# A change to a kernel

A Trainium2 kernel in raw Bass. Each change is traced through the code before it is run; then its result is given, and at the end why.

## The inputs

From the reference program:

~~~python
kernel_name = 'mk_sandwich_d2_jaxref_r8_893c63'
~~~

The reference program's inputs, by name, type and shape:

~~~text
L0_attn_x: float32 [4, 512, 256]
L0_attn_A_log: float32 [256, 16]
L0_attn_D: float32 [256]
L0_attn_W_xproj: float32 [96, 256]
L0_attn_W_dt: float32 [256, 64]
L0_attn_b_dt: float32 [256]
L0_ffn_gamma: float32 [256]
L0_ffn_beta: float32 [256]
L0_ffn_weight: float32 [256, 256]
L0_ffn_bias: float32 [256]
L0_ffn_alpha: float32 [256]
L1_attn_W_delta: float32 [256, 128]
L1_attn_W_dt: float32 [128, 256]
L1_attn_b_dt: float32 [256]
L1_attn_W_B: float32 [256, 16]
L1_attn_W_C: float32 [256, 16]
L1_attn_A_log: float32 [256, 16]
L1_attn_D: float32 [256]
L1_ffn_gate_w: float32 [16, 256]
L1_ffn_w1: float32 [16, 176, 256]
L1_ffn_w2: float32 [16, 256, 176]
L1_ffn_w3: float32 [16, 176, 256]
L1_ffn_sw1: float32 [352, 256]
L1_ffn_sw2: float32 [256, 352]
L1_ffn_sw3: float32 [352, 256]
~~~

## The kernel

This version passes the check below. Parts that the changes do not touch are left out, as marked.

~~~python
import concourse.bass as bass
from concourse import mybir
from contextlib import ExitStack
F32 = mybir.dt.float32
BF16 = mybir.dt.bfloat16
U32 = mybir.dt.uint32
ALU = mybir.AluOpType
ACT = mybir.ActivationFunctionType
AX = mybir.AxisListType
P = 128
D = 256
H = D // P
BATCH, SEQ = 4, 512
T = BATCH * SEQ
C = T // P
CQ = 4
Q = C // CQ
N = 16
RANK = (64, 128)
E = 16
ES = 18
INTER = 176
IR = INTER - P
SR = 2 * INTER - 2 * P
EPS = 1e-5
UNITS = N * H
STEPS = BATCH * N
STATE_RING, ABAR_RING, CREP_RING, V_RING, B_RING = 8, 4, 4, 4, 4
TILES = 2 * T // P + E - 1
LOADS = 4
# ... lines 31 to 37 stand in the diff
    ctx = ExitStack()
    with ctx:
        def sb(name, shape, dt=F32):
            return ctx.enter_context(nc.sbuf_tensor(name, shape, dt))
        def sem(name):
            return ctx.enter_context(nc.semaphore(name))
        X = sb("residual", [P, C, D])
        tok_a = sb("tok_a", [P, C, D])
        feat_a = sb("feat_a", [P, H, T])
# ... lines 47 to 50 left out
        w2a = arena[:, 0:ES * D].rearrange("p (e d) -> p e d", e=ES)
        w2b = arena[:, ES * D:2 * ES * D].rearrange("p (e d) -> p e d", e=ES)
        w2_last = arena[0:SR, (ES + E) * D:(ES + E + 1) * D]
# ... lines 54 to 62 left out
        f_moe = rings[:, 0:C * D].rearrange("p (c d) -> p c d", c=C)
# ... lines 64 to 67 left out
        w13_sb = sb("w13_sb", [P, H, ES, 2 * INTER])
        ident = sb("ident", [P, P])
# ... lines 70 to 122 left out
        tile_ef = sb("tile_ef", [P, TILES])
        tile_e = sb("tile_e", [P, TILES], U32)
        y_k = [tok_a, w13_sb[:, 0].rearrange("p e i -> p (e i)")[:, 0:C * D].rearrange("p (c d) -> p c d", c=C)]
        st6 = sb("st6", [P, C, 6])
        mom = sb("mom", [P, C, 2])
# ... lines 128 to 134 stand in the diff
        top2 = sb("top2", [P, C, 2])
        silu = sb("silu", [P, 2, INTER])
        gated = sb("gated", [P, 2, 2 * INTER])
        gatedT = sb("gatedT", [P, 2, 4, P])
        early = w13_sb[:, :, :, :].rearrange("p h e i -> p (h e i)")
        f_tok = [early[:, 0:C * D].rearrange("p (c d) -> p c d", c=C),
                 rings[:, ring_end:ring_end + C * D].rearrange("p (c d) -> p c d", c=C)]
        a_signT = early[:, C * D:3 * C * D // 2].bitcast(BF16).rearrange("p (h t) -> p h t", h=H)
        w_buf = early[:, 2 * C * D:3 * C * D].rearrange("p (h t) -> p h t", h=H)
        bank = [ctx.enter_context(nc.psum_tensor(f"bank{i}", [P, 512], F32)) for i in range(8)]
# ... lines 145 to 153 stand in the diff
        var_ready, std_ready = sem("var_ready"), sem("std_ready")
        scale_ready = sem("scale_ready")
        norm_ready = sem("norm_ready")
        tr_ready, tr_copied = sem("tr_ready"), sem("tr_copied")
        ytr_ready, ytr_copied = sem("ytr_ready"), sem("ytr_copied")
        ftr_ready, ftr_copied = sem("ftr_ready"), sem("ftr_copied")
        y_normed, r_normed, m_normed, y_added, r_added = (
            sem(n) for n in ("y_normed", "r_normed", "m_normed", "y_added", "r_added"))
        g_normed = sem("g_normed")
        scaled, ftok_ready, ftok_copied = sem("scaled"), sem("ftok_ready"), sem("ftok_copied")
        proj_ready, proj_copied = sem("proj_ready"), sem("proj_copied")
        pre_ready, pre_used = sem("pre_ready"), sem("pre_used")
        exp_ready, w_ready, err_ready, ln_ready = (
            sem(n) for n in ("exp_ready", "w_ready", "err_ready", "ln_ready"))
        dt_ready, u_ready, u0_ready = sem("dt_ready"), sem("u_ready"), sem("u0_ready")
        a_exp_ready, a_ready = sem("a_exp_ready"), sem("a_ready")
        bc_copied, btok_ready, btok_copied = sem("bc_copied"), sem("btok_ready"), sem("btok_copied")
        utr_ready, utr_copied = sem("utr_ready"), sem("utr_copied")
        c_stored = [sem(f"c_stored{q}") for q in range(Q)]
        crep_loaded = [sem(f"crep_loaded{k}") for k in range(CREP_RING)]
        v_ready, v_dve_ready = sem("v_ready"), sem("v_dve_ready")
        abar_ready, b_ready, h_ready, hc_ready = (
            sem(n) for n in ("abar_ready", "b_ready", "h_ready", "hc_ready"))
        state_free = sem("state_free")
        gT_cleared = sem("gT_cleared")
        ysum_free = sem("ysum_free")
        fsign_in, fsign_out, fwT_ready, fwT_copied = (
            sem(n) for n in ("fsign_in", "fsign_out", "fwT_ready", "fwT_copied"))
        ffn_ready = sem("ffn_ready")
        gate_ready, sm_in, sm_out = sem("gate_ready"), sem("sm_in"), sem("sm_out")
        up_ready, silu_ready, gated_ready, gT_ready, gT_copied, moe_ready, moe_copied = (
            sem(n) for n in ("up_ready", "silu_ready", "gated_ready", "gT_ready", "gT_copied", "moe_ready", "moe_copied"))
        onehot_ready, prefix_ready, slots_ready, experts_ready = (
            sem(n) for n in ("onehot_ready", "prefix_ready", "slots_ready", "experts_ready"))
        zeros_ready, sorted_zeroed, sorted_ready = sem("zeros_ready"), sem("sorted_zeroed"), sem("sorted_ready")
        x_loaded = [sem(f"x_loaded{k}") for k in range(LOADS)]
        y_stored = [sem(f"y_stored{k}") for k in range(LOADS)]
        xt_ready, xt_copied, tup_ready, tsilu_ready, tgated_ready, tgT_ready, tgT_copied, ty_ready, ty_copied = (
            sem(n) for n in ("xt_ready", "xt_copied", "tup_ready", "tsilu_ready", "tgated_ready", "tgT_ready",
                             "tgT_copied", "ty_ready", "ty_copied"))
        y_loaded = [sem(f"y_loaded{q}") for q in range(Q)]
        inverse_in, inverse_ready, rows_ready = sem("inverse_in"), sem("inverse_ready"), sem("rows_ready")
        out_ready = sem("out_ready")
# ... lines 197 to 204 stand in the diff
        def y_bank(q, j):
            return ysum_of[0][j] if q == 0 else bank[j]
        def norm_of(name, l):
            return {"y_add": (f_tok[l - 1], f_tok[l - 1], y_normed), "f_norm": (tok_a, X, g_normed),
                    "r_add": (f_tok[0], f_tok[0], r_normed), "m_norm": (f_moe, f_moe, m_normed)}[name]
        block = ctx.enter_context(nc.Block())
        @block.sync
        def _(sp):
            for q in range(Q):
                g = slice(q * CQ, (q + 1) * CQ)
                sp.dma_start(X[:, g, :], x.rearrange("(c p) d -> p c d", p=P)[:, g, :]).then_inc(ld_x[q], 16)
                if q == 0:
                    sp.dma_start(ident[:, :], eye).then_inc(ld_ident, 16)
            for l in range(2):
                for dst, src in ((a_sb[l], a_log[l]), (dskip_sb[l], d_skip[l]), (bdt_sb[l], b_dt[l])):
                    view = src.rearrange("(h p) n -> p h n", p=P) if dst is a_sb[l] else src
                    sp.dma_start(dst[:], view).then_inc(ld_ssm[l], 16)
                sp.dma_start(win_sb[l][:, :, :], w_in[l].rearrange("(h p) r -> p h r", p=P)).then_inc(ld_ssm[l], 16)
                sp.dma_start(wdt_sb[l][:, :], w_dt[l]).then_inc(ld_ssm[l], 16)
            sp.dma_start(fw_sb[:, :, :], weight.rearrange("(h p) d -> p h d", p=P)).then_inc(ld_ffn, 16)
            for dst, src in ((gamma_sb, gamma), (beta_sb, beta), (bias_sb, bias), (alpha_sb, alpha)):
                sp.dma_start(dst[:, :], src).then_inc(ld_ffn, 16)
# ... lines 227 to 231 left out
            def store_c(l):
                for q in range(Q):
                    t = slice(q * SEQ, (q + 1) * SEQ)
                    sp.wait_ge(bc_copied if l else proj_copied, q + 1)
                    sp.dma_start(c_rows[l][:, t], bc_rows[l][N:2 * N, t]).then_inc(c_stored[q], 16)
            def load_c(l, s):
                b, n = s // N, s % N
                if n == 0:
                    sp.wait_ge(c_stored[b], 16 * (l + 1))
                if s >= CREP_RING or l:
                    sp.wait_ge(hc_ready, l * BATCH * UNITS + H * (s + 1 - CREP_RING))
# ... lines 243 to 245 left out
            sp.wait_ge(zeros_ready, 1)
            for s in range(STEPS):
                load_c(0, s)
                lo, hi = s * TILES // STEPS, (s + 1) * TILES // STEPS
                if hi > lo:
                    sp.dma_start(x_tiles[lo:hi].rearrange("t p d -> (t p) d"), zeros[:, :]).then_inc(sorted_zeroed, 16)
            store_c(1)
            for s in range(STEPS):
                load_c(1, s)
                if s == 0:
                    sp.wait_ge(dt_ready, 2 * BATCH * H)
                if s % 2 == 0:
# ... lines 258 to 265 stand in the diff
            for i in range(TILES):
                if i >= LOADS:
                    sp.wait_ge(xt_ready, i - LOADS + 1)
                sp.dma_start(tile_x[:, i % LOADS, :], x_sorted[i * P:(i + 1) * P, :]).then_inc(x_loaded[i % LOADS], 16)
            for k in range(LOADS):
                sp.wait_ge(y_stored[k], 16 * len(range(k, TILES, LOADS)))
            for q in range(Q):
                for k in range(2):
                    first = (TILES + k * C + q * CQ) * P
                    sp.dma_start(y_k[k][:, q * CQ:(q + 1) * CQ, :],
                                 y_tok[first:first + CQ * P, :].rearrange("(c p) d -> p c d", p=P)).then_inc(y_loaded[q], 16)
            for c in range(0, C, 2):
                sp.wait_ge(out_ready, c // 2 + 1)
                sp.dma_start(out.rearrange("(c p) d -> p c d", p=P)[:, c:c + 2, :], X[:, c:c + 2, :]).then_inc(stored, 16)
            sp.wait_ge(stored, 16 * C // 2)
        @block.vector
        def _(dve):
# ... lines 283 to 285 left out
            def done(ins, times=1):
                steps[0] += times
                return ins.then_inc(dve_done, 1)
            def settle():
                dve.wait_ge(dve_done, steps[0])
            def stat(src, q, ready=None, count=0, each=1):
# ... lines 292 to 297 left out
                for c in range(q * CQ, (q + 1) * CQ):
                    ins = dve.bn_aggr(mom[:, c, :], st6[:, c, :])
# ... lines 300 to 310 left out
            def stage(name, q, l):
# ... lines 312 to 345 left out
                elif name == "dt":
# ... lines 347 to 350 left out
                    for h in range(H - 1):
                        dve.wait_ge(dt_ready, k * H + h + 1)
                        dve.tensor_tensor(uT[:, h, t], dtT[:, h, t], feat_a[:, h, t], ALU.mult).then_inc(u0_ready, 1)
# ... lines 354 to 362 left out
                elif name == "f_stat":
                    stat(X, q, y_added, q * CQ)
                elif name == "f_norm":
                    scale(name, q)
                elif name == "f_mm":
                    for h in range(H):
                        dve.wait_ge(ffn_ready, q * H + h + 1)
                        dve.tensor_scalar(feat_a[:, h, t], bank[4 + h][:, :], bias_sb[:, h:h + 1], alpha_sb[:, h:h + 1],
                                          ALU.add, ALU.mult).then_inc(scaled, 1)
                elif name == "r_stat":
# ... lines 373 to 398 stand in the diff
                    if q == 0:
                        dve.wait_ge(ld_gate, 64)
                    for k in range(2):
                        done(dve.tensor_tensor(onehot[k][:, g, :], iota_e.unsqueeze(1).to_broadcast([P, CQ, E]),
# ... lines 403 to 408 stand in the diff
                dve.tensor_scalar(a_sb[l][:, :, :], a_sb[l][:, :, :], -1.0, None, ALU.mult).then_inc(a_ready, 1)
            def b_columns(l):
                dve.wait_ge(btok_ready, l + 1)
                dve.tensor_copy(b_tok[:, :, :], bank[0][:, :].rearrange("p (c k) -> p c k", c=C)[:, :, 0:N])\
                   .then_inc(btok_copied, 1)
            def input_part(l, s):
# ... lines 415 to 418 left out
                dve.tensor_scalar(v_ring[:, s % V_RING, CQ - 1, :], tok_a[:, c, :], b_tok[:, c, n:n + 1], None, ALU.mult)\
                   .then_inc(v_dve_ready, 1)
            def y_out(l, b):
                dve.wait_ge(state_free, l * BATCH * UNITS + (b + 1) * UNITS)
                for h in range(H):
                    t = slice(b * SEQ, (b + 1) * SEQ)
                    dve.scalar_tensor_tensor(yT[:, h, t], feat_a[:, h, t], dskip_sb[l][:, h:h + 1], ysum_of[b % 2][h][:, :],
                                             ALU.mult, ALU.add).then_inc(ysum_free, 1)
            def scan(l):
# ... lines 428 to 434 left out
                for s in range(STEPS):
                    for h in range(H):
# ... lines 437 to 441 left out
                        dve.tensor_tensor_scan(state[:, u % STATE_RING, :], abar[:, u % ABAR_RING, :], bank[u % B_RING][:, :],
                                               0.0, ALU.mult, ALU.add).then_inc(h_ready, 1)
# ... lines 444 to 447 left out
            def ffn_weights():
                dve.wait_ge(ld_ffn, 80)
                for h in range(H):
                    done(dve.bn_stats(st6[:, C - H + h, :], fw_sb[:, h, :]))
                settle()
                for h in range(H):
                    done(dve.bn_aggr(mom[:, C - H + h, :], st6[:, C - H + h, :]))
                settle()
                for h in range(H):
                    ins = dve.tensor_scalar(fw_sb[:, h, :], fw_sb[:, h, :], mom[:, C - H + h, 0:1], None, ALU.subtract)
# ... lines 458 to 463 stand in the diff
            dve.memset(eps2_sb[:, :], EPS * EPS)
            for name, q in in_turn(into_ssm, range(Q)):
                stage(name, q, 0)
            scan(0)
            dve.wait_ge(ld_ident, 16)
            dve.tensor_copy(ident_bf[:, :], ident[:, :]).then_inc(fsign_in, 1)
# ... lines 470 to 485 stand in the diff
            done(dve.tensor_tensor_scan(chunk_end.rearrange("p e c -> p (e c)"), not_first,
                                        chunk_count.rearrange("p e c -> p (e c)"), 0.0, ALU.mult, ALU.add))
            shared_gates(2)
            settle()
            done(dve.tensor_tensor(more_rows, chunk_end[:, :, C - 1:C].to_broadcast([P, E, E]),
                                   iota_rows.unsqueeze(1).to_broadcast([P, E, E]), ALU.is_gt))
            settle()
            done(dve.tensor_reduce(tiles_e[:, :], more_rows, AX.X, ALU.add))
            done(dve.tensor_tensor(chunk_end, chunk_end, chunk_count, ALU.subtract))
            settle()
            done(dve.tensor_tensor_scan(tile_end[:, :], ones[:, 0:E], tiles_e[:, :], 0.0, ALU.mult, ALU.add))
# ... lines 497 to 528 left out
            for k in range(2):
                for part_p, g in inv_p[2 * k:2 * k + 2]:
                    n = g.stop - g.start
                    done(dve.tensor_tensor(part_p, iota_p.unsqueeze(1).to_broadcast([P, n, P]),
                                           slot_row[:, k, g].unsqueeze(2).to_broadcast([P, n, P]), ALU.is_equal))
                shared_gates(2)
                done(dve.tensor_tensor(inv_tile[:, k, :, TILES:], iota_tile.unsqueeze(1).to_broadcast([P, C, TILES]),
                                       slot_tile[:, k, :].unsqueeze(2).to_broadcast([P, C, TILES]), ALU.is_equal))
                settle()
                dve.tensor_tensor(inv_tile[:, k, :, 0:TILES], inv_tile[:, k, :, TILES:],
                                  iota_block[:, k, :].unsqueeze(2).to_broadcast([P, C, TILES]), ALU.mult).then_inc(inverse_in, 1)
                dve.wait_ge(inverse_in, 2 * k + 1)
# ... lines 541 to 546 stand in the diff
                settle()
                done(dve.scalar_tensor_tensor(inv_sb[:, :], work[1][:, 0:TILES], float(P), inv_sb[:, :], ALU.mult, ALU.add))
                done(dve.scalar_tensor_tensor(spare_sb[:, :], work[1][:, 0:TILES], 0.0, spare_sb[:, :], ALU.is_equal, ALU.mult))
                settle()
                dve.tensor_tensor(dest[:, :], inv_sb[:, :], spare_sb[:, :], ALU.add).then_inc(rows_ready, 1)
            done(dve.tensor_scalar(spare_sb[:, :], iota_tile, float(P), row_sb[:, 0:1], ALU.mult, ALU.add))
            shared_gates(2 * INVERSE_AT + 2 - shared_done[0])
            token_rows()
            def tile_in(at, i):
                dve.wait_ge(xt_ready, at(i + 1))
                dve.tensor_copy(tile_xT[:, i % 2].rearrange("p h t -> p (h t)"), work[i % 2][:, 0:D]).then_inc(xt_copied, 1)
            def tile_gate(at, i):
                dve.wait_ge(tsilu_ready, at(i + 1))
                dve.tensor_tensor(gated[:, i % 2, 0:INTER], silu[:, i % 2, :], bank[i % 2][:, INTER:2 * INTER],
                                  ALU.mult).then_inc(tgated_ready, 1)
            def tile_out(at, i):
                if i >= LOADS:
                    dve.wait_ge(y_stored[i % LOADS], at.stored(i))
                dve.wait_ge(ty_ready, at(i + 1))
                dve.tensor_copy(tile_y[:, i % LOADS, :], ysum[i % 2][:, 0:D]).then_inc(ty_copied, 1)
            def tile_step(at, i):
                if i >= 0:
                    tile_gate(at, i)
                if i + 2 < TILES:
# ... lines 571 to 583 stand in the diff
                            if not 0 <= c - q * CQ < CQ:
                                continue
                            if k == 0:
# ... lines 587 to 593 stand in the diff
                    stat(f_moe, q)
                elif name == "m_norm":
                    scale(name, q)
                else:
                    for c in range(q * CQ, (q + 1) * CQ, 2):
                        dve.wait_ge(m_normed, c + 2)
                        dve.tensor_tensor(X[:, c:c + 2, :], X[:, c:c + 2, :], f_moe[:, c:c + 2, :], ALU.add).then_inc(out_ready, 1)
        @block.scalar
        def _(act):
# ... lines 603 to 616 left out
            def stage(name, q, l):
# ... lines 618 to 655 left out
                elif name == "u_turn":
                    for j in range(2):
                        act.wait_ge(utr_ready, k * 2 + j + 1)
                        act.activation(tok_a[:, q * CQ + 2 * j:q * CQ + 2 * j + 2, :],
                                       bank[4 + j][:, :].rearrange("p (c d) -> p c d", c=2), ACT.Copy).then_inc(utr_copied, 1)
                elif name == "y_turn":
                    for j in range(2):
                        act.wait_ge(ytr_ready, ((l - 1) * Q + q) * 2 + j + 1)
                        act.activation(f_tok[l - 1][:, q * CQ + 2 * j:q * CQ + 2 * j + 2, :],
                                       y_bank(q, j)[:, :].rearrange("p (c d) -> p c d", c=2), ACT.Copy).then_inc(ytr_copied, 1)
                elif name == "f_turn":
                    if q == 0:
                        act.wait_ge(fsign_in, 2)
                        act.activation(fw_sign[:, :, :], fw_sb[:, :, :], ACT.Sign).then_inc(fsign_out, 1)
                        act.wait_ge(fwT_ready, 1)
                        act.activation(fw_signT[:, :, :], bank[4][:, 0:D].bitcast(BF16).rearrange("p (h d) -> p h d", h=H),
                                       ACT.Copy).then_inc(fwT_copied, 1)
                        act.wait_ge(ld_ffn, 80)
                    for h in range(H):
# ... lines 675 to 688 stand in the diff
                    b, n = s // N, s % N
                    if s >= V_RING:
                        act.wait_ge(b_ready, base + H * (s + 1 - V_RING))
                    for j in range(CQ - (s % 2 == 0)):
                        c = b * CQ + j
                        ins = act.activation(v_ring[:, s % V_RING, j, :], tok_a[:, c, :], ACT.Copy, scale=b_tok[:, c, n:n + 1])
                    ins.then_inc(v_ready, 1)
# ... lines 696 to 713 left out
                    if s + AHEAD < STEPS:
                        input_part(s + AHEAD)
            for name, q in in_turn(into_ssm, range(Q)):
                stage(name, q, 0)
            scan(0)
# ... lines 719 to 740 stand in the diff
            def tile_step(at, i):
                if 0 <= i + 1 < TILES:
                    act.wait_ge(tup_ready, at(i + 2))
                    act.activation(silu[:, (i + 1) % 2, :], bank[(i + 1) % 2][:, 0:INTER], ACT.Silu).then_inc(tsilu_ready, 1)
                if i >= 0:
# ... lines 746 to 754 stand in the diff
        def _(pool):
            def product(l):
                base = l * BATCH * UNITS
                for u in range(BATCH * UNITS):
                    k = u // H
# ... lines 760 to 763 left out
                    pool.tensor_tensor(s, s, crep[:, k % CREP_RING, :], ALU.mult).then_inc(hc_ready, 1)
            def stage(name, q, l):
                g = slice(q * CQ, (q + 1) * CQ)
                if name in ("y_add", "r_add"):
                    f, f_normed, x_added = (f_tok[l - 1], y_normed, y_added) if name == "y_add" else (f_tok[0], r_normed, r_added)
                    for c in range(q * CQ, (q + 1) * CQ):
                        n = ((l - 1) * C if name == "y_add" else 0) + c + 1
                        pool.wait_ge(f_normed, n)
                        pool.tensor_tensor(X[:, c, :], X[:, c, :], f[:, c, :], ALU.add).then_inc(x_added, 1)
                elif name == "dt":
# ... lines 774 to 776 left out
                    pool.tensor_tensor(uT[:, H - 1, t], dtT[:, H - 1, t], feat_a[:, H - 1, t], ALU.mult).then_inc(u_ready, 1)
            pool.memset(gatedT[:, :, :, :], 0.0).then_inc(gT_cleared, 1)
            for name, q in in_turn(into_ssm, range(Q)):
                stage(name, q, 0)
            product(0)
# ... lines 782 to 788 stand in the diff
                pool.wait_ge(slots_ready, k + 1)
                for c in range(C):
                    pool.indirect_dma_start(out=x_sorted, out_offset=bass.IndirectOffsetOnAxis(ap=slot_u[k][:, c:c + 1], axis=0),
                                            in_=tok_a[:, c, :], in_offset=None).then_inc(sorted_ready, 16)
            pool.wait_ge(rows_ready, 1)
            for i in range(TILES):
                pool.wait_ge(ty_copied, i + 1)
# ... lines 796 to 798 left out
        def _(pe):
            def stage(name, q, l):
                t = slice(q * SEQ, (q + 1) * SEQ)
                k = l * Q + q
                if name == "turn":
# ... lines 804 to 806 left out
                    for h in range(H):
                        for j in range(CQ):
                            ins = pe.transpose(work[h][:, j * P:(j + 1) * P], tok_a[:, q * CQ + j, h * P:(h + 1) * P],
                                               ident[:, :])
                        ins.then_inc(tr_ready, 1)
                elif name == "proj":
# ... lines 813 to 822 left out
                    for j, (lo, hi) in enumerate([(0, r), (r, r + 2 * N)] if l else [(0, r + 2 * N)]):
                        for h in range(H):
                            ins = pe.matmul(bank[j][0:hi - lo, :], win_sb[l][:, h, lo:hi], feat_a[:, h, t],
                                            start=h == 0, stop=h == H - 1)
                        ins.then_inc(proj_ready, 1)
# ... lines 828 to 839 left out
                elif name == "gate":
                    if q == 0:
                        pe.wait_ge(ld_gate, 64)
                    pe.wait_ge(tr_copied, (k + 1) * H)
                    for j in range(CQ):
                        c = q * CQ + j
                        for h in range(H):
# ... lines 847 to 852 stand in the diff
                    for j in range(2):
                        if q:
                            pe.wait_ge(utr_copied, (k - 1) * 2 + j + 1)
                        for i in range(2):
                            c = q * CQ + 2 * j + i
                            for h in range(H):
                                ins = pe.transpose(bank[4 + j][:, (i * H + h) * P:(i * H + h + 1) * P],
                                                   uT[:, h, c * P:(c + 1) * P], ident[:, :])
                        ins.then_inc(utr_ready, 1)
                elif name == "y_turn":
# ... lines 863 to 867 left out
                    else:
                        pe.wait_ge(ytr_copied, ((l - 1) * Q + q) * H)
                    for j in range(2):
                        for i in range(2):
                            c = q * CQ + 2 * j + i
                            for h in range(H):
                                ins = pe.transpose(y_bank(q, j)[:, (i * H + h) * P:(i * H + h + 1) * P],
                                                   yT[:, h, c * P:(c + 1) * P], ident[:, :])
                        ins.then_inc(ytr_ready, 1)
                elif name == "f_turn":
                    if q == 0:
                        pe.wait_ge(fsign_out, 1)
                        for i in range(H):
                            for h in range(H):
                                o = bank[4][:, 0:D].bitcast(BF16)[:, i * D + h * P:i * D + (h + 1) * P]
                                ins = pe.transpose(o, fw_sign[:, h, i * P:(i + 1) * P], ident_bf[:, :])
# ... lines 884 to 887 left out
                    for h in range(H):
                        for j in range(CQ):
                            ins = pe.transpose(bank[2 + h][:, j * P:(j + 1) * P], tok_a[:, q * CQ + j, h * P:(h + 1) * P],
                                               ident[:, :])
                        ins.then_inc(ftr_ready, 1)
                elif name == "f_mm":
# ... lines 894 to 898 left out
                    for i in range(H):
                        for h in range(H):
                            ins = pe.matmul(bank[4 + i][:, :], fw_signT[:, h, i * P:(i + 1) * P], a_signT[:, h, t],
                                            start=h == 0, stop=h == H - 1)
                        ins.then_inc(ffn_ready, 1)
                elif name == "f_back":
                    pe.wait_ge(scaled, (q + 1) * H)
                    pe.wait_ge(ytr_copied if q == 0 else ftok_copied, Q * 2 if q == 0 else q * 2)
                    for j in range(2):
                        for i in range(2):
                            c = q * CQ + 2 * j + i
                            for h in range(H):
                                ins = pe.transpose(bank[j][:, (i * H + h) * P:(i * H + h + 1) * P],
                                                   feat_a[:, h, c * P:(c + 1) * P], ident[:, :])
                        ins.then_inc(ftok_ready, 1)
            def scan(l):
                base = l * BATCH * UNITS
                def inputs(u):
# ... lines 917 to 923 left out
                    for j in range(CQ):
                        ins = pe.transpose(bank[u % B_RING][:, j * P:(j + 1) * P], v_ring[:, s % V_RING, j, h * P:(h + 1) * P],
# ... lines 926 to 944 left out
                    total(u)
            def b_columns(l):
                pe.wait_ge(bc_copied if l else proj_copied, Q)
                lo = 0 if l else RANK[0]
                for c in range(C):
# ... lines 950 to 955 stand in the diff
            scan(0)
            for name, q in in_turn(out_of_ssm + ffn + into_ssm, range(Q)):
# ... lines 958 to 970 stand in the diff
            def down(o, e, k, first, last):
                pe.matmul(ysum[o][:, 0:D], gatedT[:, k, 0, :], w2a[:, e, :], start=first, stop=False)
                return pe.matmul(ysum[o][:, 0:D], gatedT[:, k, 3, :], w2b[:, e, :], start=False, stop=last)
            def expert_rows():
                pe.wait_ge(onehot_ready, Q)
                flat = picked.rearrange("p c e -> p (c e)")
                pe.matmul(work[0][:, 0:C * E], upper_sb[:, :], flat, start=True, stop=True)
                pe.matmul(work[1][:, 0:C * E], ones[:, :], flat, start=True, stop=True).then_inc(prefix_ready, 1)
            def inverse():
                pe.wait_ge(inverse_in, 4)
                for k in range(2):
                    for c in range(C):
# ... lines 983 to 1014 stand in the diff
            def tile_step(at, i):
                if 0 <= i + 1 < TILES:
                    pe.reg_load(expert_reg[(i + 1) % LOADS], tile_e[0:1, at.slice(i + 1)])
                if i + 2 < TILES:
                    j = i + 2
                    pe.wait_ge(x_loaded[j % LOADS], at.loaded(j))
                    for h in range(H):
                        if h and i >= 3:
                            pe.wait_ge(ty_copied, at(i - 2))
                        ins = pe.transpose(work[j % 2][:, h * P:(h + 1) * P], tile_x[:, j % LOADS, h * P:(h + 1) * P], ident[:, :])
                    ins.then_inc(xt_ready, 1)
                if 0 <= i + 1 < TILES:
                    pe.wait_ge(xt_copied, at(i + 2))
                    up([tile_xT[:, (i + 1) % 2, h, :] for h in range(H)], bass.ds(expert(i + 1), 1), (i + 1) % 2).then_inc(tup_ready, 1)
                if i >= 0:
                    pe.wait_ge(tgated_ready, at(i + 1))
                    turn(i % 2).then_inc(tgT_ready, 1)
                if i >= 1:
                    tile_down(at, i - 1)
            def tile_down(at, i):
                if i >= TILES - 3:
# ... lines 1036 to 1051 stand in the diff
            if 0 <= step - q < len(stages):
                yield stages[step - q], q
class Tile:
    def __init__(self, m=None):
        self.m = m
# ... lines 1057 to 1061 left out
    def stored(self, i):
# ... lines 1063 to 1114 left out
~~~

## The check

Each version is built for the chip and then run in the instruction-level simulator with its race detector on. The run must end, and the outputs must be finite and agree with the reference within bounds. A version can fail by a data race, a semaphore race, a deadlock, NaN or inf, wrong values, a read of memory that it has not written, or a refusal by the build. The simulator fills memory that was never written with NaN and refuses most reads of bytes that still belong to an earlier tile.

## Change 1, to the kernel above

~~~diff
--- before.py
+++ after.py
@@ -31,7 +31,6 @@
 AHEAD = 2
 SUM_LAG = 6
 INVERSE_AT = 11
-SHARED_FIRST = 13
 ZERO_TILES = 2
 def sandwich_kernel(nc, x, eye, a_log, d_skip, w_in, w_dt, b_dt, gamma, beta, weight, bias, alpha,
                     gate_wt, upper, counts, w13, w2, w2s, row_id, c_rows, x_sorted, y_tok, out):
@@ -128,7 +127,8 @@
         std = sb("std", [P, C])
         rstd, shift = sb("rstd", [P, C]), sb("shift", [P, C])
         eps_sb, eps2_sb = sb("eps_sb", [P, 1]), sb("eps2_sb", [P, 1])
-        probs = sb("probs", [P, C, E])
+        gates = sb("gates", [P, C, E + 2])
+        weights = gates[:, :, E:E + 2]
         row = sb("row", [P, C])
         top8 = sb("top8", [P, C, 8])
         top8i = sb("top8i", [P, C, 8], U32)
@@ -145,9 +145,9 @@
         ysum = bank[4:6]
         ysum_of = [bank[4:6], bank[6:8]]
         work = bank[6:8]
-        logits = [b[:, 0:CQ * E].rearrange("p (c e) -> p c e", c=CQ) for b in bank[2:2 + Q]]
-        ld_ident, ld_ffn, ld_gate, ld_w13, ld_w2, stored = (
-            sem(n) for n in ("ld_ident", "ld_ffn", "ld_gate", "ld_w13", "ld_w2", "stored"))
+        logits = [bank[4][:, D + q * CQ * E:D + (q + 1) * CQ * E].rearrange("p (c e) -> p c e", c=CQ) for q in range(Q)]
+        ld_ident, ld_ffn, ld_gate, ld_w13, ld_w2, ld_w2s, stored = (
+            sem(n) for n in ("ld_ident", "ld_ffn", "ld_gate", "ld_w13", "ld_w2", "ld_w2s", "stored"))
         ld_x = [sem(f"ld_x{q}") for q in range(Q)]
         ld_ssm = [sem(f"ld_ssm{l}") for l in range(2)]
         dve_done = sem("dve_done")
@@ -197,8 +197,11 @@
         into_ssm = ["x_stat", "x_norm", "turn", "proj", "pre", "err", "log", "b_cols", "dt", "u_turn"]
         out_of_ssm = ["y_turn", "y_stat", "y_add"]
         ffn = ["f_stat", "f_norm", "f_turn", "f_mm", "f_back", "r_stat", "r_add"]
-        routing = ["x_stat", "x_norm", "turn", "gate", "softmax", "pick"]
-        combine = [("gates", 1), ("m_add", 0), ("gates", 2), ("m_add", 1), ("gates", C - SHARED_FIRST),
+        routing = ["x_stat", "x_norm", "turn", "gate", "pick"]
+        last = list(in_turn(out_of_ssm + routing))
+        last.insert(last.index(("turn", 3)), ("shared", 0))
+        last.insert(last.index(("gate", 3)), ("shared_gates", 0))
+        combine = [("m_add", 0), ("m_add", 1),
                    ("m_stat", 0), ("m_stat", 1), ("m_add", 2), ("m_norm", 0), ("m_stat", 2), ("m_norm", 1),
                    ("m_add", 3), ("m_out", 0), ("m_stat", 3), ("m_norm", 2), ("m_out", 1), ("m_norm", 3),
                    ("m_out", 2), ("m_out", 3)]
@@ -258,8 +261,8 @@
                     for e in range(s // 2 * ES // (STEPS // 2), (s // 2 + 1) * ES // (STEPS // 2)):
                         sp.dma_start(w13_sb[:, :, e, :], w13[e].rearrange("(h p) i -> p h i", p=P)).then_inc(ld_w13, 16)
             sp.wait_ge(ytr_copied, 2 * Q * H)
-            sp.dma_start(w2a[:, E:ES, :], w2s[0:2 * P, :].rearrange("(k p) d -> p k d", p=P)).then_inc(ld_w2, 16)
-            sp.dma_start(w2_last, w2s[2 * P:2 * INTER, :]).then_inc(ld_w2, 16)
+            sp.dma_start(w2a[:, E:ES, :], w2s[0:2 * P, :].rearrange("(k p) d -> p k d", p=P)).then_inc(ld_w2s, 16)
+            sp.dma_start(w2_last, w2s[2 * P:2 * INTER, :]).then_inc(ld_w2s, 16)
             sp.dma_start(w2a[:, 0:E, :], w2[:, 0:P, :].rearrange("e p d -> p e d")).then_inc(ld_w2, 16)
             sp.dma_start(w2b[:, 0:E, :], w2[:, P:2 * P, :].rearrange("e p d -> p e d")).then_inc(ld_w2, 16)
             sp.wait_ge(sorted_ready, 16 * 2 * C)
@@ -373,26 +376,15 @@
                     stat(f_tok[0], q, ftok_copied, q * 2, 2)
                 elif name == "r_add":
                     scale(name, q)
-                elif name == "softmax":
+                elif name == "pick":
                     dve.wait_ge(gate_ready, q + 1)
-                    done(dve.tensor_reduce(row[:, g], logits[q], AX.X, ALU.max))
-                    settle()
-                    dve.tensor_tensor(probs[:, g, :], logits[q], row[:, g].unsqueeze(2).to_broadcast([P, CQ, E]),
-                                      ALU.subtract).then_inc(sm_in, 1)
-                elif name == "pick":
-                    dve.wait_ge(sm_out, q + 1)
-                    done(dve.tensor_reduce(row[:, g], probs[:, g, :], AX.X, ALU.add))
-                    settle()
-                    done(dve.reciprocal(row[:, g], row[:, g]))
-                    settle()
-                    done(dve.tensor_tensor(probs[:, g, :], probs[:, g, :], row[:, g].unsqueeze(2).to_broadcast([P, CQ, E]),
-                                           ALU.mult))
+                    done(dve.tensor_copy(gates[:, g, 0:E], logits[q]))
                     settle()
                     for c in range(q * CQ, (q + 1) * CQ):
-                        done(dve.max(top8[:, c, :], probs[:, c, :]))
+                        done(dve.max(top8[:, c, :], gates[:, c, 0:E]))
                     settle()
                     for c in range(q * CQ, (q + 1) * CQ):
-                        done(dve.max_index(top8i[:, c, :], top8[:, c, :], probs[:, c, :]))
+                        done(dve.max_index(top8i[:, c, :], top8[:, c, :], gates[:, c, 0:E]))
                     settle()
                     done(dve.tensor_copy(top2[:, g, :], top8i[:, g, 0:2]))
                     settle()
@@ -403,6 +395,8 @@
                                                top2[:, g, k:k + 1].to_broadcast([P, CQ, E]), ALU.is_equal))
                     settle()
                     dve.tensor_tensor(picked[:, g, :], onehot[0][:, g, :], onehot[1][:, g, :], ALU.add).then_inc(onehot_ready, 1)
+                elif name == "shared_gates":
+                    shared_gates(2)
             def ssm_weights(l):
                 dve.wait_ge(ld_ssm[l], 80)
                 dve.wait_ge(a_exp_ready, l + 1)
@@ -458,6 +452,14 @@
                 ins.then_inc(fsign_in, 1)
                 dve.wait_ge(fsign_in, 2)
                 ssm_weights(1)
+            shared_done = [0]
+            def shared_gates(n):
+                for i in range(shared_done[0], shared_done[0] + n):
+                    dve.wait_ge(silu_ready, i + 1)
+                    c, g = i // 2, i % 2
+                    dve.tensor_tensor(gated[:, c % 2, g * INTER:(g + 1) * INTER], silu[:, g, :], bank[g][:, INTER:2 * INTER],
+                                      ALU.mult).then_inc(gated_ready, 1)
+                shared_done[0] += n
             dve.memset(zeros[:, :], 0.0).then_inc(zeros_ready, 1)
             dve.memset(ones[:, :], 1.0)
             dve.memset(eps_sb[:, :], EPS)
@@ -470,16 +472,8 @@
             for name, q in in_turn(out_of_ssm + ffn + into_ssm, range(Q)):
                 stage(name, q, 1)
             scan(1)
-            for name, q in in_turn(out_of_ssm + routing):
+            for name, q in last:
                 stage(name, q, 2)
-            shared_done = [0]
-            def shared_gates(n):
-                for i in range(shared_done[0], shared_done[0] + n):
-                    dve.wait_ge(silu_ready, i + 1)
-                    c, g = i // 2, i % 2
-                    dve.tensor_tensor(gated[:, c % 2, g * INTER:(g + 1) * INTER], silu[:, g, :], bank[g][:, INTER:2 * INTER],
-                                      ALU.mult).then_inc(gated_ready, 1)
-                shared_done[0] += n
             dve.wait_ge(prefix_ready, 1)
             done(dve.tensor_copy(chunk_count, work[1][:, 0:C * E].rearrange("p (c e) -> p e c", c=C)))
             settle()
@@ -541,6 +535,17 @@
                 dve.tensor_scalar(inv_tile[:, k, :, TILES:], inv_tile[:, k, :, TILES:], row_sb[:, 0:1], None,
                                   ALU.mult).then_inc(inverse_in, 1)
                 shared_gates(2)
+            def softmax():
+                done(dve.tensor_copy(weights, top8[:, :, 0:2]))
+                settle()
+                dve.tensor_tensor(gates[:, :, :], gates[:, :, :], top8[:, :, 0:1].to_broadcast([P, C, E + 2]), ALU.subtract)\
+                   .then_inc(sm_in, 1)
+                dve.wait_ge(sm_out, 1)
+                done(dve.tensor_reduce(row[:, :], gates[:, :, 0:E], AX.X, ALU.add))
+                settle()
+                done(dve.reciprocal(row[:, :], row[:, :]))
+                settle()
+                done(dve.tensor_tensor(weights, weights, row[:, :].unsqueeze(2).to_broadcast([P, C, 2]), ALU.mult))
             def token_rows():
                 dve.wait_ge(inverse_ready, 1)
                 done(dve.tensor_copy(inv_sb[:, :], work[1][:, TILES:2 * TILES]))
@@ -571,13 +576,12 @@
                     tile_in(at, i + 2)
                 if i >= 1:
                     tile_out(at, i - 1)
-            shared_gates(2 * SHARED_FIRST - shared_done[0])
+            shared_gates(2 * C - shared_done[0])
+            softmax()
             run_tiles(dve, tile_step)
             tile_out(Tile(), TILES - 1)
             for name, q in combine:
-                if name == "gates":
-                    shared_gates(2 * (SHARED_FIRST + q) - shared_done[0])
-                elif name == "m_add":
+                if name == "m_add":
                     dve.wait_ge(moe_copied, (q + 1) * CQ)
                     for j in range(CQ + 1):
                         for k, c in ((0, q * CQ + j), (1, q * CQ + j - 1)):
@@ -587,7 +591,7 @@
                                 dve.wait_ge(y_loaded[q], 16 * 2)
                             else:
                                 dve.wait_ge(dve_done, steps[0] - (j < CQ))
-                            done(dve.scalar_tensor_tensor(f_moe[:, c, :], y_k[k][:, c, :], top8[:, c, k:k + 1],
+                            done(dve.scalar_tensor_tensor(f_moe[:, c, :], y_k[k][:, c, :], weights[:, c, k:k + 1],
                                                           f_moe[:, c, :], ALU.mult, ALU.add))
                     settle()
                 elif name == "m_stat":
@@ -675,14 +679,26 @@
                         act.wait_ge(ftr_ready, q * H + h + 1)
                         act.activation(a_signT[:, h, t], bank[2 + h][:, :], ACT.Sign, scale=gamma_sb[:, h:h + 1],
                                        bias=beta_sb[:, h:h + 1]).then_inc(ftr_copied, 1)
-                elif name == "softmax":
-                    act.wait_ge(sm_in, q + 1)
-                    act.activation(probs[:, g, :], probs[:, g, :], ACT.Exp).then_inc(sm_out, 1)
+                elif name == "shared":
+                    shared_step(q)
                 elif name == "f_back":
                     for j in range(2):
                         act.wait_ge(ftok_ready, q * 2 + j + 1)
                         act.activation(f_tok[0][:, q * CQ + 2 * j:q * CQ + 2 * j + 2, :],
                                        bank[j][:, :].rearrange("p (c d) -> p c d", c=2), ACT.Copy).then_inc(ftok_copied, 1)
+            def shared_step(c):
+                if c < C:
+                    for g in range(2):
+                        act.wait_ge(up_ready, 2 * c + g + 1)
+                        act.activation(silu[:, g, :], bank[g][:, 0:INTER], ACT.Silu).then_inc(silu_ready, 1)
+                if 0 <= c - 1 < C:
+                    k = (c - 1) % 2
+                    act.wait_ge(gT_ready, c)
+                    act.activation(gatedT[:, k, 0:2, :], bank[2 + k][:, 0:2 * P].rearrange("p (a b) -> p a b", a=2), ACT.Copy)
+                    act.activation(gatedT[0:SR, k, 2, :], bank[2 + k][0:SR, 2 * P:3 * P], ACT.Copy).then_inc(gT_copied, 1)
+                if c >= 2:
+                    act.wait_ge(moe_ready, c - 1)
+                    act.activation(f_moe[:, c - 2, :], ysum[c % 2][:, 0:D], ACT.Copy).then_inc(moe_copied, 1)
             def scan(l):
                 base = l * BATCH * UNITS
                 def input_part(s):
@@ -719,22 +735,8 @@
             for name, q in in_turn(out_of_ssm + ffn + into_ssm, range(Q)):
                 stage(name, q, 1)
             scan(1)
-            for name, q in in_turn(out_of_ssm + routing):
+            for name, q in last:
                 stage(name, q, 2)
-            def shared(lo, hi):
-                for c in range(lo, hi + 2):
-                    if c < hi:
-                        for g in range(2):
-                            act.wait_ge(up_ready, 2 * c + g + 1)
-                            act.activation(silu[:, g, :], bank[g][:, 0:INTER], ACT.Silu).then_inc(silu_ready, 1)
-                    if lo <= c - 1 < hi:
-                        k = (c - 1) % 2
-                        act.wait_ge(gT_ready, c)
-                        act.activation(gatedT[:, k, 0:2, :], bank[2 + k][:, 0:2 * P].rearrange("p (a b) -> p a b", a=2), ACT.Copy)
-                        act.activation(gatedT[0:SR, k, 2, :], bank[2 + k][0:SR, 2 * P:3 * P], ACT.Copy).then_inc(gT_copied, 1)
-                    if c - 2 >= lo:
-                        act.wait_ge(moe_ready, c - 1)
-                        act.activation(f_moe[:, c - 2, :], ysum[c % 2][:, 0:D], ACT.Copy).then_inc(moe_copied, 1)
             def turned_out(k):
                 act.activation(gatedT[:, k, 0, :], bank[2 + k][:, 0:P], ACT.Copy)
                 return act.activation(gatedT[0:IR, k, 3, :], bank[2 + k][0:IR, P:2 * P], ACT.Copy)
@@ -746,9 +748,12 @@
                     act.wait_ge(tgT_ready, at(i + 1))
                     turned_out(i % 2).then_inc(tgT_copied, 1)
             act.wait_ge(gT_cleared, 1)
-            shared(0, SHARED_FIRST)
+            for c in range(1, C + 2):
+                shared_step(c)
+            act.wait_ge(sm_in, 1)
+            act.activation(gates[:, :, :], gates[:, :, :], ACT.Exp).then_inc(sm_out, 1)
+            act.preload_act_table_set("silu_and_others")
             run_tiles(act, tile_step)
-            shared(SHARED_FIRST, C)
             for name, q in combine:
                 stage(name, q, 2)
         @block.gpsimd
@@ -782,7 +787,7 @@
             for name, q in in_turn(out_of_ssm + ffn + into_ssm, range(Q)):
                 stage(name, q, 1)
             product(1)
-            for name, q in in_turn(out_of_ssm + routing):
+            for name, q in last:
                 stage(name, q, 2)
             pool.wait_ge(sorted_zeroed, 16 * TILES)
             for k in range(2):
@@ -847,6 +852,8 @@
                             ins = pe.matmul(logits[q][:, j, :], feat_a[:, h, c * P:(c + 1) * P], gatew_sb[:, h, :],
                                             start=h == 0, stop=h == H - 1)
                     ins.then_inc(gate_ready, 1)
+                elif name == "shared":
+                    shared_step(q)
                 elif name == "u_turn":
                     pe.wait_ge(u0_ready, k + 1)
                     pe.wait_ge(u_ready, k + 1)
@@ -950,6 +957,38 @@
                     ins = pe.transpose(bank[0][:, c * 2 * N:(c + 1) * 2 * N], bc_rows[l][:, c * P:(c + 1) * P],
                                        ident[lo:lo + 2 * N, lo:lo + 2 * N])
                 ins.then_inc(btok_ready, 1)
+            def up(xT, e, k):
+                for h in range(H):
+                    ins = pe.matmul(bank[k][:, 0:2 * INTER], xT[h], w13_sb[:, h, e, :], start=h == 0, stop=h == H - 1)
+                return ins
+            def shared_step(c):
+                if c == 0:
+                    pe.wait_ge(ld_w13, 16 * ES)
+                    pe.wait_ge(ytr_copied, 2 * Q * 2)
+                if c < C:
+                    for g in range(2):
+                        if c:
+                            pe.wait_ge(gated_ready, 2 * c - 1 + g)
+                        up([feat_a[:, h, c * P:(c + 1) * P] for h in range(H)], E + g, g).then_inc(up_ready, 1)
+                if c == 1:
+                    expert_rows()
+                if 0 <= c - 1 < C:
+                    k = (c - 1) % 2
+                    pe.wait_ge(gated_ready, 2 * c)
+                    for a in range(3):
+                        m = P if a < 2 else SR
+                        ins = pe.transpose(bank[2 + k][0:m, a * P:(a + 1) * P], gated[:, k, a * P:a * P + m], ident[:, :])
+                    ins.then_inc(gT_ready, 1)
+                if c >= 2:
+                    k = c % 2
+                    if c == 2:
+                        pe.wait_ge(ld_w2s, 32)
+                    pe.wait_ge(gT_copied, c - 1)
+                    if c >= 4:
+                        pe.wait_ge(moe_copied, c - 3)
+                    pe.matmul(ysum[k][:, 0:D], gatedT[:, k, 0, :], w2a[:, E, :], start=True, stop=False)
+                    pe.matmul(ysum[k][:, 0:D], gatedT[:, k, 1, :], w2a[:, E + 1, :], start=False, stop=False)
+                    pe.matmul(ysum[k][:, 0:D], gatedT[0:SR, k, 2, :], w2_last, start=False, stop=True).then_inc(moe_ready, 1)
             pe.wait_ge(ld_ident, 16)
             for name, q in in_turn(into_ssm, range(Q)):
                 stage(name, q, 0)
@@ -958,13 +997,9 @@
                 if name != "y_turn" or q > 1:
                     stage(name, q, 1)
             scan(1)
-            for name, q in in_turn(out_of_ssm + routing):
+            for name, q in last:
                 if name != "y_turn" or q > 1:
                     stage(name, q, 2)
-            def up(xT, e, k):
-                for h in range(H):
-                    ins = pe.matmul(bank[k][:, 0:2 * INTER], xT[h], w13_sb[:, h, e, :], start=h == 0, stop=h == H - 1)
-                return ins
             def turn(k):
                 pe.transpose(bank[2 + k][:, 0:P], gated[:, k, 0:P], ident[:, :])
                 return pe.transpose(bank[2 + k][0:IR, P:2 * P], gated[:, k, P:INTER], ident[:, :])
@@ -983,32 +1018,6 @@
                         ins = pe.matmul(work[1][:, 0:2 * TILES], (inv_p1[:, c, :] if k else inv_p0[c // (C // 2)][:, c % (C // 2), :]), inv_tile[:, k, c, :],
                                         start=k == 0 and c == 0, stop=k == 1 and c == C - 1)
                 ins.then_inc(inverse_ready, 1)
-            def shared(lo, hi):
-                for c in range(lo, hi + 2):
-                    if c == INVERSE_AT + 1 and lo == 0:
-                        inverse()
-                    if c < hi:
-                        for g in range(2):
-                            if c:
-                                pe.wait_ge(gated_ready, 2 * c - 1 + g)
-                            up([feat_a[:, h, c * P:(c + 1) * P] for h in range(H)], E + g, g).then_inc(up_ready, 1)
-                    if c == 0:
-                        expert_rows()
-                    if lo <= c - 1 < hi:
-                        k = (c - 1) % 2
-                        pe.wait_ge(gated_ready, 2 * c)
-                        for a in range(3):
-                            m = P if a < 2 else SR
-                            ins = pe.transpose(bank[2 + k][0:m, a * P:(a + 1) * P], gated[:, k, a * P:a * P + m], ident[:, :])
-                        ins.then_inc(gT_ready, 1)
-                    if c - 2 >= lo:
-                        k = c % 2
-                        pe.wait_ge(gT_copied, c - 1)
-                        if c >= 4:
-                            pe.wait_ge(moe_copied, c - 3)
-                        pe.matmul(ysum[k][:, 0:D], gatedT[:, k, 0, :], w2a[:, E, :], start=True, stop=False)
-                        pe.matmul(ysum[k][:, 0:D], gatedT[:, k, 1, :], w2a[:, E + 1, :], start=False, stop=False)
-                        pe.matmul(ysum[k][:, 0:D], gatedT[0:SR, k, 2, :], w2_last, start=False, stop=True).then_inc(moe_ready, 1)
             expert_reg = [pe.alloc_register(f"expert{k}") for k in range(LOADS)]
             def expert(i):
                 return pe.snap(expert_reg[i % LOADS], min_val=0, max_val=E - 1)
@@ -1036,16 +1045,16 @@
                     pe.wait_ge(ty_copied, i - 1)
                 pe.wait_ge(tgT_copied, at(i + 1))
                 down(i % 2, bass.ds(expert(i), 1), i % 2, True, True).then_inc(ty_ready, 1)
-            pe.wait_ge(ld_w13, 16 * ES)
-            pe.wait_ge(ld_w2, 64)
-            shared(0, SHARED_FIRST)
-            pe.wait_ge(moe_copied, SHARED_FIRST)
+            for c in range(1, C + 2):
+                if c == INVERSE_AT + 1:
+                    inverse()
+                shared_step(c)
+            pe.wait_ge(ld_w2, 32)
+            pe.wait_ge(moe_copied, C)
             pe.wait_ge(experts_ready, 1)
             pe.wait_ge(rows_ready, 1)
             run_tiles(pe, tile_step)
             tile_down(Tile(), TILES - 1)
-            pe.wait_ge(ty_copied, TILES)
-            shared(SHARED_FIRST, C)
 def in_turn(stages, batches=range(Q - 1, -1, -1)):
     for step in range(len(stages) + Q - 1):
         for q in batches:
~~~

### Trace

1. Hunks in order.
- `SHARED_FIRST` goes. `probs` becomes `gates` [P,C,18], with `weights` as its columns 16:18.
- `logits` moves from banks 2..5, one per q, to bank 4 columns 256+64q.
- `ld_w2s` is split from `ld_w2`.
- `last` adds ("shared",0) and ("shared_gates",0). `combine` loses its gate entries.
- DVE: `pick` takes raw logits; one late `softmax()`; `shared_gates` is defined earlier; `m_add` reads `weights`.
- ACT: `shared_step`, one Exp, and a table preload.
- Pool loops over `last`.
- PE: `up` and `shared_step` are defined earlier, `expert_rows` moves to c==1, all 16 shared chunks run before the tiles, and the trailing `ty_copied` wait goes.

2. Order of `last`. The eight stages are y_turn, y_stat, y_add, x_stat, x_norm, turn, gate, pick, with q descending.
- Step 6: x_stat 3, x_norm 2, turn 1, gate 0.
- Step 7: x_norm 3, turn 2, gate 1, pick 0.
- Step 8: shared 0, turn 3, gate 2, pick 1.
- Step 9: shared_gates 0, gate 3, pick 2.
- Step 10: pick 3.

3. Does the early shared step deadlock? PE `shared_step(0)` waits for `ld_w13` 16*18 and `ytr_copied` 16. ACT makes the last y_turn copies at step 3, and SP issues the w13 loads inside scan 1's loop. ACT's Silu follows `up_ready` 1 and 2, and DVE's gates follow `silu_ready` 1 and 2. PE's turn 3 needs x_norm 3, which DVE passes at step 7, before its shared gates. No cycle appears.

4. Inputs of chunk 0: `feat_a[:, h, 0:128]` belongs to q=0, and gate 0 has already waited for `tr_copied`. Banks 0 and 1 were read by y_turn copies, closed by `pe.wait_ge(ytr_copied, 2 * Q * 2)`.

5. Chunk 1: `up` waits for `gated_ready` 1 and 2, both given by the early `shared_gates(2)`. `expert_rows` then waits for `onehot_ready` 4. DVE's `prefix_ready` wait comes after all picks, so each side arrives. The transposes need `gated_ready` 2. Chunk 2 needs 3 and 4, from the `shared_gates(2)` after `chunk_end`.

6. Middle: at c=11 PE needs `gated_ready` 22, and at c=12 `inverse()` needs `inverse_in` 4. DVE tops up to 24, which is chunks 0..11, all issued before `inverse()`. The early pair raises the running total by two; the calls within 497-528 are left out, so whether the top-up count stays nonnegative cannot be confirmed. Last: `2 * C - shared_done[0]` is 8 if the top-up held, chunks 12..15. PE c=16 transposes chunk 15 and c=17 multiplies it; ACT copies `f_moe[:,15]` at c=17. PE's `moe_copied` 16 is met.

7. Weights: `ld_w2s` receives two DMAs, 32, waited for at c=2. `ld_w2` receives two, 32, waited for before the tiles. Both totals are complete counts.

8. `gatedT` reuse: ACT writes slot k for chunk c-1 after the preceding step's `moe_ready` c-2, which covers chunk c-3, the slot's earlier reader. The memset is covered by `act.wait_ge(gT_cleared, 1)`, since step 0 writes only `silu`. Bank 2+k is reused after the preceding `gT_copied` c-2.

9. Softmax arithmetic: top8 of raw logits gives the same order. The top two logits enter columns 16:18, the maximum is subtracted from all 18, Exp runs once, columns 0:16 are summed, and columns 16:18 are divided. All 18 columns are written before the subtract. ACT reaches `sm_in` after chunk 15; DVE reaches `sm_in` after gate 32. `sm_out` orders the way back.

10. `weights` is last written with `done`, with no settle printed before `m_add`. The first reader waits for `y_loaded`, which follows stores of tiles that DVE copied later in its FIFO queue. This closes along that chain, though `run_tiles` is left out. The removed `ty_copied` wait guarded shared writes to ysum after the tiles, and those writes no longer exist.

11. Does a down product disturb the logits? Chunk 0 writes bank 4 columns 0:256 at c=2, while pick 3 reads columns 448:512. `pe.wait_ge(onehot_ready, Q)` at c=1 comes after every pick's copy. Ordered. Accumulation is also sound: each logits group runs h=0 and h=1 back to back, so a `start` clearing the bank's bits breaks no open group.

12. Is the copy of one q ordered with the gate matmuls of the next? PE at gate 1 waits only for `pe.wait_ge(tr_copied, (k + 1) * H)`, then writes bank 4 columns 320:384. DVE at pick 0 waits for `gate_ready` 1 and runs `tensor_copy(gates[:, g, 0:E], logits[q])`, reading bank 4 columns 256:320. Turn 1's data comes from x_norm 1, before pick 0, so `tr_copied` does not imply that pick 0 is done. `gate_ready` 1 says only that gate 0 is done.

13. Test later pairs for an indirect order. Gate 2 follows turn 3, which needs x_norm 3, but DVE issues pick 0 after x_norm 3. Gate 2 therefore has no order with pick 0 or pick 1; gate 3 has none with pick 1 or pick 2. `onehot_ready` is first waited for after gate 3. `shared_step(0)` waits for nothing from a pick.

14. Are disjoint columns enough? All 128 partitions of one 2 KiB bank are involved. The Trainium skill's PSUM page says that a TensorE write and a VectorE read of one bank and quadrant at once raise a collision, even at disjoint columns. Formerly each q had its own bank, so gate 1 wrote bank 3 while softmax 0 read bank 2. The change removes that separation and adds no wait.

15. `preload_act_table_set("silu_and_others")`: the Trainium skill does not say whether that call or set name exists. Space: `gates` adds 128 bytes per partition.

16. Ranking: the shared pipeline, softmax and weights close on printed lines, apart from the unseen gate calls. The unclosed fault is bank 4, PE gate q+1 against DVE pick q, unordered on every schedule, though overlap in time is only possible. The forecast is a PSUM bank conflict; the doubt is whether the detector flags disjoint columns or overlap misses.

Verdict before the run: it fails with a data race (chance of passing: 44 in 100).

### Result

The version failed with a data race.

~~~text
PsumBankConflict: PSUM bank conflict (core 0): DVE READ(bank4) and the earlier PE WRITE(bank4) both use PSUM bank 4, partitions 0-31, and nothing orders them: the earlier instruction is PE instruction #1666 and engine DVE is only synchronized with PE instructions through #1652.
Prior Instruction I-8207 :  PE Matmult out=[dt.float32@bank4_set+352:[[512, 128], [1, 16]]] in=[dt.float32@gatew_sb_set+16:[[32, 128], [1, 16]], dt.float32@feat_a_set+2816:[[4096, 128], [1, 128]]] start_tensor_calc=False stop_tensor_calc=True tile_size=(128, 128) tile_position=(0, 0) 
Current Instruction I-2387 : DVE TensorCopy wait:S[gate_ready]>=1 out=[dt.float32@gates_set:[[288, 128], [18, 4], [1, 16]]] in=[dt.float32@bank4_set+256:[[512, 128], [1, 64]]]  update:S[dve_done]++1
~~~

## Trying a fix

Steps 12 to 14 found it: I-8207 is gate 1's last matmul, writing bank4+352; I-2387 is pick 0's copy from bank4+256, waiting only for gate_ready 1. Each q needs its own bank again; banks 2 to 5 are free until onehot_ready reaches 4.

~~~diff
--- before.py
+++ after.py
@@ -146,5 +146,5 @@
         ysum_of = [bank[4:6], bank[6:8]]
         work = bank[6:8]
-        logits = [bank[4][:, D + q * CQ * E:D + (q + 1) * CQ * E].rearrange("p (c e) -> p c e", c=CQ) for q in range(Q)]
+        logits = [b[:, 0:CQ * E].rearrange("p (c e) -> p c e", c=CQ) for b in bank[2:2 + Q]]
         ld_ident, ld_ffn, ld_gate, ld_w13, ld_w2, ld_w2s, stored = (
             sem(n) for n in ("ld_ident", "ld_ffn", "ld_gate", "ld_w13", "ld_w2", "ld_w2s", "stored"))
~~~

Gate q and pick q now meet only in bank 2+q, ordered by gate_ready. The early shared chunk touches banks 0 and 1; banks 2 to 5 are rewritten only after PE waits for onehot_ready 4. No wait or space is added. The remaining risk is a second fault: left-out shared_gates calls may upset the top-up count, or the late softmax and its table preload may misbehave. Chance of passing: 85 in 100.

The patched version passed the check.

The pass bears out that one bank per q removes the conflict: gate q+1 and pick q stay unordered but no longer share a bank. The patched version was not run on a chip. The patch cures the fault with no added wait and gives up only the packing of logits into one bank. "banks 2 to 5 are free until onehot_ready reaches 4" is too wide: ACT's `y_turn` 0 reads banks 4 and 5 at step 0, before gates 2 and 3. I-8207 is also not gate 1's last matmul: bank4+352 is 256 + 64 + 32, which is j=2 with h=1, and the j=3 matmuls, which write bank4+368, follow it. No other printed place needs mending.

## Why change 1 failed

The rule that decides the case is in the Trainium skill's PSUM page: a TensorE write and a VectorE read of one bank and quadrant collide even at disjoint columns. Before the change each q had its own bank, so `gate_ready` was all the order that a gate and its softmax needed. On a chip an overlap ends with status 1004 and mostly wrong reads (not run).

The trace in hindsight. Steps 12, 13 and 14 decided it, and they hold. The later pairs of step 13 (gates 2 and 3) are the same fault, not named by the message; the restored banks remove them too. The result settles step 16's doubt: disjoint columns of one bank are flagged. The patched version keeps the preload call doubted in step 15 and the early shared step, so neither fails the check. Step 6 leaned on the left-out calls in 497-528 and step 10 on `run_tiles`; both said so, and the pass bears them out for the check.

To carry over. When a change packs PSUM regions that had a bank each into one bank, check that every access by one engine is ordered, directly or through a chain of waits, with the accesses of the other engines to the neighbouring regions in the same quadrants, because disjoint columns do not separate two engines within a bank and quadrant.
